# Ordering TensorE score matmuls against VectorE reads of the attention PSUM tensor at the start of each layer's software pipeline

A Trainium2 kernel in raw Bass, reviewed for correctness before it was run.

## The reference

~~~python
import numpy as np
import jax
import jax.numpy as jnp
def _softmax(x, axis=-1):
    return jax.nn.softmax(x, axis=axis)
def _gelu(x):
    return jax.nn.gelu(x, approximate=True)
def _silu(x):
    return jax.nn.silu(x)
def _sigmoid(x):
    return jax.nn.sigmoid(x)
def _layernorm(x, axis=-1, eps=1e-05):
    m = jnp.mean(x, axis=axis, keepdims=True)
    v = jnp.var(x, axis=axis, keepdims=True)
    return (x - m) / jnp.sqrt(v + eps)
def _scatter_add(tgt, idx, src, axis=0):
    return tgt.at[idx].add(src)
def _segment_sum(src, seg, n):
    return jax.ops.segment_sum(src, seg, n)
kernel_name = 'mk_adj_resnorm_d2_adj_r2_57f39b'
def setup_inputs(seed: int=0):
    np.random.seed(seed)
    _w = jnp.asarray
    def _rec_inputs():
        import jax
        import jax.numpy as jnp
        _gk = jax.random.key(seed)
        x = -0.000125 + 0.9999 * jax.random.normal(jax.random.fold_in(_gk, 1), (128, 64, 512), jnp.float32)
        _a = jax.random.bernoulli(jax.random.fold_in(_gk, 2), 0.125, (64, 64))
        adj = _a.astype(jnp.int32)
        return (x, adj)
    x, adj = _rec_inputs()
    def _L0_gnn_setup():
        import jax, jax.numpy as jnp
        import numpy as np
        B, N, E, H = (64, 256, 512, 16)
        DH = E // H
        key = jax.random.key(seed)
        ks = jax.random.split(key, 5)
        x = jax.random.normal(ks[0], (B, N, E), dtype=jnp.float32)
        Wqkv = jax.random.normal(ks[1], (E, 3 * E), dtype=jnp.float32) * 0.02
        bqkv = jnp.zeros((3 * E,), dtype=jnp.float32)
        Wproj = jax.random.normal(ks[2], (E, E), dtype=jnp.float32) * 0.02
        bproj = jnp.zeros((E,), dtype=jnp.float32)
        adj = jax.random.randint(ks[3], (N, N), 0, 2, dtype=jnp.int32)
        return {'x': x, 'Wqkv': Wqkv, 'bqkv': bqkv, 'Wproj': Wproj, 'bproj': bproj, 'adj': adj}
    _L0_gnn_all = _L0_gnn_setup()
    _L0_gnn_in = {k: v for k, v in _L0_gnn_all.items() if k in ('Wqkv', 'bqkv', 'Wproj', 'bproj')}
    del _L0_gnn_all
    def _L1_gnn_setup():
        import jax, jax.numpy as jnp
        import numpy as np
        B, N, E, H = (64, 256, 512, 16)
        DH = E // H
        key = jax.random.key(seed)
        ks = jax.random.split(key, 5)
        x = jax.random.normal(ks[0], (B, N, E), dtype=jnp.float32)
        Wqkv = jax.random.normal(ks[1], (E, 3 * E), dtype=jnp.float32) * 0.02
        bqkv = jnp.zeros((3 * E,), dtype=jnp.float32)
        Wproj = jax.random.normal(ks[2], (E, E), dtype=jnp.float32) * 0.02
        bproj = jnp.zeros((E,), dtype=jnp.float32)
        adj = jax.random.randint(ks[3], (N, N), 0, 2, dtype=jnp.int32)
        return {'x': x, 'Wqkv': Wqkv, 'bqkv': bqkv, 'Wproj': Wproj, 'bproj': bproj, 'adj': adj}
    _L1_gnn_all = _L1_gnn_setup()
    _L1_gnn_in = {k: v for k, v in _L1_gnn_all.items() if k in ('Wqkv', 'bqkv', 'Wproj', 'bproj')}
    del _L1_gnn_all
    return {'x': x, 'adj': adj, 'L0_gnn_Wqkv': _L0_gnn_in['Wqkv'], 'L0_gnn_bqkv': _L0_gnn_in['bqkv'], 'L0_gnn_Wproj': _L0_gnn_in['Wproj'], 'L0_gnn_bproj': _L0_gnn_in['bproj'], 'L1_gnn_Wqkv': _L1_gnn_in['Wqkv'], 'L1_gnn_bqkv': _L1_gnn_in['bqkv'], 'L1_gnn_Wproj': _L1_gnn_in['Wproj'], 'L1_gnn_bproj': _L1_gnn_in['bproj']}
def reference(x, adj, L0_gnn_Wqkv, L0_gnn_bqkv, L0_gnn_Wproj, L0_gnn_bproj, L1_gnn_Wqkv, L1_gnn_bqkv, L1_gnn_Wproj, L1_gnn_bproj):
    import jax
    import jax.numpy as jnp
    def _L0_gnn_ref(x, Wqkv, bqkv, Wproj, bproj, adj):
        import jax, jax.numpy as jnp
        import numpy as np
        B, N, E, H = (64, 256, 512, 16)
        DH = E // H
        b, n, e = x.shape
        h, dh = (H, e // H)
        qkv = (x @ Wqkv + bqkv).reshape(b, n, 3, h, dh)
        qkv = jnp.transpose(qkv, (2, 0, 3, 1, 4))
        q, k, v = (qkv[0], qkv[1], qkv[2])
        mask = adj + jnp.eye(n, dtype=adj.dtype) > 0
        scale = 1.0 / jnp.sqrt(jnp.asarray(dh, dtype=x.dtype))
        scores = jnp.einsum('bhnd,bhmd->bhnm', q, k) * scale
        scores = jnp.where(mask[None, None], scores, jnp.finfo(scores.dtype).min)
        attn = jax.nn.softmax(scores, axis=-1)
        y = jnp.einsum('bhnm,bhmd->bhnd', attn, v)
        y = jnp.transpose(y, (0, 2, 1, 3)).reshape(b, n, e)
        return y @ Wproj + bproj
    def _L1_gnn_ref(x, Wqkv, bqkv, Wproj, bproj, adj):
        import jax, jax.numpy as jnp
        import numpy as np
        B, N, E, H = (64, 256, 512, 16)
        DH = E // H
        b, n, e = x.shape
        h, dh = (H, e // H)
        qkv = (x @ Wqkv + bqkv).reshape(b, n, 3, h, dh)
        qkv = jnp.transpose(qkv, (2, 0, 3, 1, 4))
        q, k, v = (qkv[0], qkv[1], qkv[2])
        mask = adj + jnp.eye(n, dtype=adj.dtype) > 0
        scale = 1.0 / jnp.sqrt(jnp.asarray(dh, dtype=x.dtype))
        scores = jnp.einsum('bhnd,bhmd->bhnm', q, k) * scale
        scores = jnp.where(mask[None, None], scores, jnp.finfo(scores.dtype).min)
        attn = jax.nn.softmax(scores, axis=-1)
        y = jnp.einsum('bhnm,bhmd->bhnd', attn, v)
        y = jnp.transpose(y, (0, 2, 1, 3)).reshape(b, n, e)
        return y @ Wproj + bproj
    x = _layernorm(x + _L0_gnn_ref(x, L0_gnn_Wqkv, L0_gnn_bqkv, L0_gnn_Wproj, L0_gnn_bproj, adj), axis=-1)
    x = _layernorm(x + _L1_gnn_ref(x, L1_gnn_Wqkv, L1_gnn_bqkv, L1_gnn_Wproj, L1_gnn_bproj, adj), axis=-1)
    return x
_drawn_inputs = setup_inputs
def setup_inputs(seed=0):
    import zlib
    import numpy as np
    out = dict(_drawn_inputs(seed))
    spreads = {'L0_gnn_bqkv': (0.0, 0.1),
     'L0_gnn_bproj': (0.0, 0.1),
     'L1_gnn_bqkv': (0.0, 0.1),
     'L1_gnn_bproj': (0.0, 0.1)}
    factors = {}
    for name, (base, spread) in spreads.items():
        noise = np.random.default_rng([zlib.crc32(name.encode()), seed]).standard_normal(out[name].shape)
        drawn = base * np.exp(spread * noise) if base else spread * noise
        out[name] = jnp.asarray(drawn.astype(out[name].dtype))
    for name, factor in factors.items():
        out[name] = (out[name] * factor).astype(out[name].dtype)
    return out
~~~

## The kernel before

This version failed with a data race:

~~~text
PsumBankConflict: PSUM bank conflict (core 0): PE WRITE(att) and the earlier DVE READ(att) both use PSUM bank 4, partitions 0-31, and nothing orders them: the earlier instruction is DVE instruction #18 and engine PE is only synchronized with DVE instructions through #17. Two engines may not access one 2048-byte PSUM bank within the same 32-partition quadrant at the same time, reads included and whether or not their bytes overlap (here partitions 0-127 on DVE and 0-63 on PE): the bank is one single-ported RAM per partition and the hardware does not arbitrate. On trn2 the NEFF runs to completion and NRT reports TRAINIUM_NC_ERROR_TYPE_PSUM_COLLISION (NRT_EXEC_COMPLETED_WITH_ERR, code 1004), a colliding read can return corrupted data and a colliding Activation or DVE write is mostly dropped; measured for every pairing of a PE write, an Activation read or write and a DVE read or write in one block, clean across quadrants and across banks. Order the two with a semaphore wait, or put them on different banks. (neuron-cc's scheduler fences such pairs, in a pass concourse does not run; Tile serializes the accesses to each PSUM bank.)
Prior Instruction I-5428 : DVE TensorTensor wait:S[scores_ready]>=1 out=[dt.float32@probs_set:[[2048, 128], [1, 1024]]] in=[dt.float32@att_set:[[2048, 128], [512, 4], [1, 256]], dt.float32@mask_set:[[64, 128], [0, 4], [0, 4], [1, 64]]] op=AluOpType.add  update:S[masked_done]++1
[cut]
~~~

~~~python
from contextlib import ExitStack
import concourse.bass as bass
import concourse.mybir as mybir
F32 = mybir.dt.float32
F32R = mybir.dt.float32r
I32 = mybir.dt.int32
ALU = mybir.AluOpType
ACT = mybir.ActivationFunctionType
AX_X = mybir.AxisListType.X
P = 128
NODES = 64
E = 512
HEADS = 16
DH = E // HEADS
TOKENS = 128 * NODES
GROUP = 512
STAGES = TOKENS // GROUP
PAIRS = GROUP // P
KT = E // P
BLK = 4
WCOLS = 4 * E
V0, PROJ0 = 2 * E, 3 * E
LAYER_PAIRS = STAGES * PAIRS
EPS = 1e-5
MASKED = -3.0e38
SCALE = float(DH) ** -0.5
UNITS = 12
LANES = 3
def build(nc, x, adj, weights, out):
    ctx = ExitStack()
    with ctx:
        def sb(name, shape, dt=F32):
            return ctx.enter_context(nc.sbuf_tensor(name, shape, dt))
        def sem(name):
            return ctx.enter_context(nc.semaphore(name))
        hidden = nc.dram_tensor("hidden", [TOKENS, E], F32).ap()
        w_hi = sb("w_hi", [P, KT, WCOLS], F32R)
        w_lo = sb("w_lo", [P, KT, WCOLS], F32R)
        w_raw = sb("w_raw", [P, 2, WCOLS])
        bias_qkv = sb("bias_qkv", [P, 12])
        bias_v_wide = sb("bias_v_wide", [P, KT, P])
        bias_out = sb("bias_out", [P, E])
        x_in = sb("x_in", [P, PAIRS, E])
        x_res = sb("x_res", [P, 2, PAIRS, E])
        xT_hi = sb("xT_hi", [P, KT, GROUP], F32R)
        xT_lo = sb("xT_lo", [P, KT, GROUP], F32R)
        qkT = sb("qkT", [P, 2, 8, GROUP])
        v_sel = sb("v_sel", [P, 2, PAIRS, 2, E // 2])
        probs = sb("probs", [P, 2, HEADS * NODES])
        probsT = sb("probsT", [P, 2 * GROUP])
        yT_hi = sb("yT_hi", [P, 2, 2 * P], F32R)
        yT_lo = sb("yT_lo", [P, 2, 2 * P], F32R)
        normed = sb("normed", [P, PAIRS, E])
        row_max = sb("row_max", [P, HEADS])
        row_sum = sb("row_sum", [P, HEADS])
        row_inv = sb("row_inv", [P, HEADS])
        stats = sb("stats", [P, 6])
        mean_var = sb("mean_var", [P, 2, 2])
        var_eps = sb("var_eps", [P, 1])
        rstd = sb("rstd", [P, 2])
        minus_half = sb("minus_half", [P, 1])
        epsilon = sb("epsilon", [P, 1])
        ident = sb("ident", [P, P])
        eye = sb("eye", [P, NODES])
        adj_in = sb("adj_in", [P, NODES], I32)
        mask = sb("mask", [P, NODES])
        acc = ctx.enter_context(nc.psum_tensor("acc", [P, 4, 512], F32))
        att = ctx.enter_context(nc.psum_tensor("att", [P, 4, 512], F32))
        adj_loaded = sem("adj_loaded")
        x_loaded = sem("x_loaded")
        w_loaded = [sem(f"w_loaded{b}") for b in range(2)]
        bias_loaded = sem("bias_loaded")
        stored = [sem(f"stored{b}") for b in range(PAIRS)]
        bias_mixed = sem("bias_mixed")
        xT_ready = sem("xT_ready")
        unit_ready = [sem(f"unit_ready{i}") for i in range(LANES)]
        scores_ready = sem("scores_ready")
        probsT_ready = sem("probsT_ready")
        yT_ready = sem("yT_ready")
        proj_ready = sem("proj_ready")
        attend_begun = sem("attend_begun")
        w_hi_done = sem("w_hi_done")
        xT_hi_done = sem("xT_hi_done")
        unit_saved = [sem(f"unit_saved{i}") for i in range(LANES)]
        exp_done = sem("exp_done")
        probsT_saved = sem("probsT_saved")
        yT_hi_done = sem("yT_hi_done")
        setup = sem("setup")
        wide_done = sem("wide_done")
        w_lo_done = sem("w_lo_done")
        bias_out_done = sem("bias_out_done")
        xT_lo_done = sem("xT_lo_done")
        masked_done = sem("masked_done")
        max_done = sem("max_done")
        shifted_done = sem("shifted_done")
        sum_done = sem("sum_done")
        inv_done = sem("inv_done")
        probs_done = sem("probs_done")
        yT_lo_done = sem("yT_lo_done")
        residual_done = sem("residual_done")
        stats_done = sem("stats_done")
        mean_var_done = sem("mean_var_done")
        aggregate_begun = sem("aggregate_begun")
        normed_done = sem("normed_done")
        zeroed = sem("zeroed")
        consts_done = sem("consts_done")
        x_res_done = sem("x_res_done")
        var_eps_done = sem("var_eps_done")
        rstd_done = sem("rstd_done")
        block = ctx.enter_context(nc.Block())
        def unit_place(u):
            return u % LANES, u // LANES
        def stages(eng, stage):
            stage(0, 0, True, False)
            with eng.Fori(PAIRS, LAYER_PAIRS - 3 * PAIRS + 1, 2 * PAIRS) as n:
                stage(n, 1, False, False)
                stage(n + PAIRS, 0, False, False)
            stage(LAYER_PAIRS - PAIRS, 1, False, True)
        @block.sync
        def _(sp):
            for half in range(2):
                sp.dma_start(adj_in[NODES * half:NODES * (half + 1), :], adj).then_inc(adj_loaded, 16)
            for layer in range(2):
                BASE = layer * LAYER_PAIRS
                wqkv, bqkv, wproj, bproj = weights[layer]
                src = (x if layer == 0 else hidden).rearrange("(t p) e -> p t e", p=P)
                dst = (hidden if layer == 0 else out).rearrange("(t p) e -> p t e", p=P)
                def load_weights(kt):
                    rows = slice(P * kt, P * (kt + 1))
                    sp.dma_start(w_raw[:, kt % 2, 0:PROJ0], wqkv[rows, :]).then_inc(w_loaded[kt % 2], 16)
                    sp.dma_start(w_raw[:, kt % 2, PROJ0:WCOLS], wproj[rows, :]).then_inc(w_loaded[kt % 2], 16)
                if layer:
                    for b in range(PAIRS):
                        sp.wait_ge(stored[b], 16 * STAGES)
                sp.dma_start(x_in[:], src[:, 0:PAIRS, :]).then_inc(x_loaded, 16)
                load_weights(0)
                load_weights(1)
                sp.dma_start(bias_qkv[:], bqkv).then_inc(bias_loaded, 16)
                sp.dma_start(bias_out[:], bproj.partition_broadcast(P)).then_inc(bias_loaded, 16)
                for kt in (2, 3):
                    sp.wait_ge(w_lo_done, 4 * layer + kt - 1)
                    sp.wait_ge(bias_mixed, 4 * layer + kt - 1)
                    load_weights(kt)
                sp.wait_ge(xT_ready, BASE + PAIRS)
                sp.wait_ge(x_res_done, BASE + PAIRS)
                sp.dma_start(x_in[:], src[:, PAIRS:2 * PAIRS, :]).then_inc(x_loaded, 16)
                def stage(n, par, first, last):
                    for p in range(PAIRS):
                        if not (first and p < 2):
                            sp.wait_ge(normed_done, BASE + n + p - 1)
                            sp.dma_start(dst[:, bass.ds(n + p - 2, 1), :],
                                         normed[:, (p + 2) % 4:(p + 2) % 4 + 1, :]).then_inc(stored[(p + 2) % 4], 16)
                        if p == 3 and not last:
                            sp.wait_ge(xT_ready, BASE + n + 2 * PAIRS)
                            sp.wait_ge(x_res_done, BASE + n + 2 * PAIRS)
                            sp.dma_start(x_in[:], src[:, bass.ds(n + 2 * PAIRS, PAIRS), :]).then_inc(x_loaded, 16)
                stage(0, 0, True, False)
                with sp.Fori(PAIRS, LAYER_PAIRS - 5 * PAIRS + 1, 2 * PAIRS) as n:
                    stage(n, 1, False, False)
                    stage(n + PAIRS, 0, False, False)
                stage(LAYER_PAIRS - 3 * PAIRS, 1, False, False)
                stage(LAYER_PAIRS - 2 * PAIRS, 0, False, True)
                stage(LAYER_PAIRS - PAIRS, 1, False, True)
                for pair in (LAYER_PAIRS - 2, LAYER_PAIRS - 1):
                    sp.wait_ge(normed_done, BASE + pair + 1)
                    sp.dma_start(dst[:, pair:pair + 1, :],
                                 normed[:, pair % 4:pair % 4 + 1, :]).then_inc(stored[pair % 4], 16)
            for b in range(PAIRS):
                sp.wait_ge(stored[b], 2 * 16 * STAGES)
        @block.tensor
        def _(pe):
            def transpose_x(n, BASE):
                pe.wait_ge(x_loaded, 4 * (BASE + n) + 16)
                for i in range(LANES):
                    pe.wait_ge(unit_saved[i], BASE + n)
                for ft in range(KT):
                    for t in range(PAIRS):
                        last = nc.tensor.transpose(acc[:, ft, P * t:P * (t + 1)],
                                                   x_in[:, t, P * ft:P * (ft + 1)], ident[:])
                    last.then_inc(xT_ready, 1)
            def unit(u, n, BASE):
                lane, turn = unit_place(u)
                if turn == 0:
                    pe.wait_ge(xT_lo_done, BASE + n + PAIRS)
                else:
                    pe.wait_ge(unit_saved[lane], BASE + n + turn)
                for kt in range(KT):
                    for i, (w, xt) in enumerate(((w_hi, xT_hi), (w_hi, xT_lo), (w_lo, xT_hi))):
                        if u < 8:
                            fixed, moving = w[:, kt, P * u:P * (u + 1)], xt[:, kt, :]
                        else:
                            fixed, moving = xt[:, kt, P * (u - 8):P * (u - 7)], w[:, kt, V0:PROJ0]
                        last = nc.tensor.matmul(acc[:, lane, :], fixed, moving,
                                                start=(kt == 0 and i == 0), stop=(kt == KT - 1 and i == 2))
                last.then_inc(unit_ready[lane], 1)
            def scores(n, p, par, BASE):
                if p == 0:
                    for i in range(LANES):
                        pe.wait_ge(unit_saved[i], BASE + n + PAIRS)
                for blk in range(BLK):
                    for a in range(4):
                        rows = slice(DH * a, DH * (a + 1))
                        for b in range(2):
                            tok = slice(P * p + NODES * b, P * p + NODES * (b + 1))
                            last = nc.tensor.matmul(att[NODES * b:NODES * (b + 1), a, NODES * blk:NODES * (blk + 1)],
                                                    qkT[rows, par, blk, tok], qkT[rows, par, 4 + blk, tok],
                                                    start=True, stop=True)
                last.then_inc(scores_ready, 1)
            def transpose_probs(n, p, drained, BASE):
                pe.wait_ge(probs_done, BASE + n + p)
                if drained:
                    pe.wait_ge(masked_done, BASE + n + p + 1)
                for t in range(8):
                    last = nc.tensor.transpose(att[:, t // 4, P * (t % 4):P * (t % 4 + 1)],
                                               probs[:, (p + 1) % 2, P * t:P * (t + 1)], ident[:])
                last.then_inc(probsT_ready, 1)
            def attend(n, p, par, BASE):
                q = (p + 3) % 4
                vpar = par if p else 1 - par
                pe.wait_ge(probsT_saved, BASE + n + p).then_inc(attend_begun, 1)
                for a in range(4):
                    for j in range(2):
                        for s in range(2):
                            rows = slice(NODES * s, NODES * (s + 1))
                            for b in range(2):
                                last = nc.tensor.matmul(
                                    att[DH * a:DH * (a + 1), 2 + s, P * j + NODES * b:P * j + NODES * (b + 1)],
                                    v_sel[rows, vpar, q, b, P * j + DH * a:P * j + DH * (a + 1)],
                                    probsT[rows, P * (2 * a + j) + NODES * b:P * (2 * a + j) + NODES * (b + 1)],
                                    start=True, stop=True)
                last.then_inc(yT_ready, 1)
            def project(n, p, BASE, after_pair):
                pe.wait_ge(yT_lo_done, BASE + n + p)
                if after_pair:
                    pe.wait_ge(residual_done, BASE + n + p - 1)
                for blk in range(BLK):
                    for i, (w, yt) in enumerate(((w_hi, yT_hi), (w_lo, yT_hi), (w_hi, yT_lo))):
                        last = nc.tensor.matmul(acc[:, 3, :], yt[:, blk % 2, P * (blk // 2):P * (blk // 2 + 1)],
                                                w[:, blk, PROJ0:WCOLS],
                                                start=(blk == 0 and i == 0), stop=(blk == BLK - 1 and i == 2))
                last.then_inc(proj_ready, 1)
            pe.wait_ge(consts_done, 5)
            for layer in range(2):
                BASE = layer * LAYER_PAIRS
                pe.wait_ge(wide_done, layer + 1)
                if layer:
                    pe.wait_ge(residual_done, BASE)
                for kt in range(KT):
                    pe.wait_ge(w_loaded[kt % 2], 32 * (2 * layer + kt // 2 + 1))
                    nc.tensor.matmul(acc[:, 3, :], bias_v_wide[:, kt, :], w_raw[:, kt % 2, PROJ0:WCOLS],
                                     start=(kt == 0), stop=(kt == KT - 1)).then_inc(bias_mixed, 1)
                pe.wait_ge(bias_out_done, layer + 1)
                transpose_x(0, BASE)
                pe.wait_ge(w_lo_done, 4 * (layer + 1))
                for u in range(UNITS):
                    unit(u, 0, BASE)
                def stage(n, par, first, last):
                    if not last:
                        if not first:
                            pe.wait_ge(residual_done, BASE + n - 1)
                        transpose_x(n + PAIRS, BASE)
                    for p in range(PAIRS):
                        before = not (first and p == 0)
                        scores(n, p, par, BASE)
                        if not last:
                            unit(3 * p, n + PAIRS, BASE)
                        if before:
                            transpose_probs(n, p, True, BASE)
                        if not last:
                            unit(3 * p + 1, n + PAIRS, BASE)
                        if before:
                            attend(n, p, par, BASE)
                        if not last:
                            unit(3 * p + 2, n + PAIRS, BASE)
                        if before:
                            project(n, p, BASE, not (first and p == 1))
                stages(pe, stage)
                transpose_probs(LAYER_PAIRS, 0, False, BASE)
                attend(LAYER_PAIRS, 0, 0, BASE)
                project(LAYER_PAIRS, 0, BASE, True)
        @block.scalar
        def _(act):
            def split_x(n, BASE):
                for ft in range(KT):
                    act.wait_ge(xT_ready, BASE + n + ft + 1)
                    nc.scalar.activation(xT_hi[:, ft, :], acc[:, ft, :], ACT.Copy).then_inc(xT_hi_done, 1)
            def save(u, n, par, BASE):
                lane, turn = unit_place(u)
                act.wait_ge(unit_ready[lane], BASE + n + turn + 1)
                if u < 8:
                    nc.scalar.activation(qkT[:, par, u, :], acc[:, lane, :], ACT.Identity,
                                         bias=bias_qkv[:, u:u + 1]).then_inc(unit_saved[lane], 1)
                    return
                for b in range(2):
                    for s in range(2):
                        src = acc[NODES * b:NODES * (b + 1), lane, :].rearrange("t (j s c) -> t s j c", j=2, s=2)
                        dst = v_sel[NODES * s:NODES * (s + 1), par, u - 8, b, :].rearrange("t (j c) -> t j c", j=2)
                        last = nc.scalar.activation(dst, src[:, s, :, :], ACT.Copy)
                last.then_inc(unit_saved[lane], 1)
            def save_probsT(n, p, BASE):
                act.wait_ge(probsT_ready, BASE + n + p)
                nc.scalar.activation(probsT[:].rearrange("t (b c) -> t b c", b=2), att[:, 0:2, :],
                                     ACT.Copy).then_inc(probsT_saved, 1)
            def split_y(n, p, BASE):
                act.wait_ge(yT_ready, BASE + n + p)
                nc.scalar.activation(yT_hi[:], att[:, 2:4, 0:2 * P], ACT.Copy).then_inc(yT_hi_done, 1)
            for layer in range(2):
                BASE = layer * LAYER_PAIRS
                if layer:
                    act.wait_ge(proj_ready, BASE)
                for kt in range(KT):
                    act.wait_ge(w_loaded[kt % 2], 32 * (2 * layer + kt // 2 + 1))
                    nc.scalar.activation(w_hi[:, kt, :], w_raw[:, kt % 2, :], ACT.Copy).then_inc(w_hi_done, 1)
                act.wait_ge(bias_loaded, 32 * (layer + 1))
                split_x(0, BASE)
                for u in range(UNITS):
                    save(u, 0, 0, BASE)
                def stage(n, par, first, last):
                    if not last:
                        split_x(n + PAIRS, BASE)
                    for p in range(PAIRS):
                        before = not (first and p == 0)
                        if not last:
                            save(3 * p, n + PAIRS, 1 - par, BASE)
                        if before:
                            save_probsT(n, p, BASE)
                        act.wait_ge(shifted_done, BASE + n + p + 1)
                        nc.scalar.activation(probs[:, p % 2, :], probs[:, p % 2, :], ACT.Exp,
                                             scale=SCALE).then_inc(exp_done, 1)
                        if not last:
                            save(3 * p + 1, n + PAIRS, 1 - par, BASE)
                        if before:
                            split_y(n, p, BASE)
                        if not last:
                            save(3 * p + 2, n + PAIRS, 1 - par, BASE)
                stages(act, stage)
                save_probsT(LAYER_PAIRS, 0, BASE)
                split_y(LAYER_PAIRS, 0, BASE)
        @block.vector
        def _(dve):
            dve.wait_ge(adj_loaded, 32)
            dve.wait_ge(consts_done, 5)
            nc.vector.tensor_tensor(mask[:], adj_in[:], eye[:], ALU.add).then_inc(setup, 1)
            dve.wait_ge(setup, 1)
            nc.vector.tensor_scalar(mask[:], mask[:], 0.0, 1.0, ALU.is_gt, ALU.subtract).then_inc(setup, 1)
            dve.wait_ge(setup, 2)
            nc.vector.tensor_scalar(mask[:], mask[:], -MASKED, None, ALU.mult).then_inc(setup, 1)
            dve.wait_ge(setup, 3)
            def by_head(ap):
                return ap.unsqueeze(2).broadcast_to([P, HEADS, NODES])
            def split_x(n, BASE):
                for ft in range(KT):
                    dve.wait_ge(xT_hi_done, BASE + n + ft + 1)
                    nc.vector.tensor_tensor(xT_lo[:, ft, :], acc[:, ft, :], xT_hi[:, ft, :].bitcast(F32),
                                            ALU.subtract).then_inc(xT_lo_done, 1)
            def shift_scores(n, p, BASE):
                heads = probs[:, p % 2, :].rearrange("t (h m) -> t h m", h=HEADS)
                dve.wait_ge(scores_ready, BASE + n + p + 1)
                nc.vector.tensor_tensor(
                    probs[:, p % 2, :].rearrange("t (a b m) -> t a b m", a=4, b=BLK),
                    att[:, :, 0:NODES * BLK].rearrange("t a (b m) -> t a b m", b=BLK),
                    mask[:].unsqueeze(1).unsqueeze(1).broadcast_to([P, 4, BLK, NODES]),
                    ALU.add).then_inc(masked_done, 1)
                dve.wait_ge(masked_done, BASE + n + p + 1)
                nc.vector.tensor_reduce(row_max[:], heads, AX_X, ALU.max).then_inc(max_done, 1)
                dve.wait_ge(max_done, BASE + n + p + 1)
                nc.vector.tensor_tensor(heads, heads, by_head(row_max[:]), ALU.subtract).then_inc(shifted_done, 1)
            def normalise_probs(n, p, BASE):
                heads = probs[:, p % 2, :].rearrange("t (h m) -> t h m", h=HEADS)
                dve.wait_ge(exp_done, BASE + n + p + 1)
                nc.vector.tensor_reduce(row_sum[:], heads, AX_X, ALU.add).then_inc(sum_done, 1)
                dve.wait_ge(sum_done, BASE + n + p + 1)
                nc.vector.reciprocal(row_inv[:], row_sum[:]).then_inc(inv_done, 1)
                dve.wait_ge(inv_done, BASE + n + p + 1)
                nc.vector.tensor_tensor(heads, heads, by_head(row_inv[:]), ALU.mult).then_inc(probs_done, 1)
            def split_y(n, p, BASE):
                dve.wait_ge(yT_hi_done, BASE + n + p)
                nc.vector.tensor_tensor(yT_lo[:], att[:, 2:4, 0:2 * P], yT_hi[:].bitcast(F32),
                                        ALU.subtract).then_inc(yT_lo_done, 1)
            def residual(n, p, par, BASE):
                q = (p + 3) % 4
                rpar = par if p else 1 - par
                dve.wait_ge(proj_ready, BASE + n + p)
                dve.wait_ge(x_res_done, BASE + n + p)
                nc.vector.tensor_tensor(x_res[:, rpar, q, :], acc[:, 3, :], x_res[:, rpar, q, :],
                                        ALU.add).then_inc(residual_done, 1)
                dve.wait_ge(residual_done, BASE + n + p)
                nc.vector.bn_stats(stats[:], x_res[:, rpar, q, :]).then_inc(stats_done, 1)
                dve.wait_ge(stats_done, BASE + n + p).then_inc(aggregate_begun, 1)
                nc.vector.bn_aggr(mean_var[:, q % 2, :], stats[:]).then_inc(mean_var_done, 1)
            def normalise(n, p, par, BASE, stored_before):
                q = (p + 2) % 4
                rpar = par if p > 1 else 1 - par
                dve.wait_ge(rstd_done, BASE + n + p - 1)
                if stored_before:
                    dve.wait_ge(stored[q], 4 * (BASE + n) - (0 if p > 1 else 16))
                nc.vector.tensor_scalar(normed[:, q, :], x_res[:, rpar, q, :], mean_var[:, q % 2, 0:1],
                                        rstd[:, q % 2:q % 2 + 1], ALU.subtract, ALU.mult).then_inc(normed_done, 1)
            for layer in range(2):
                BASE = layer * LAYER_PAIRS
                dve.wait_ge(bias_loaded, 32 * (layer + 1))
                nc.vector.tensor_copy(bias_v_wide[:], bias_qkv[:, 8:12].unsqueeze(2).broadcast_to([P, KT, P])).then_inc(wide_done, 1)
                for kt in range(KT):
                    dve.wait_ge(w_hi_done, 4 * layer + kt + 1)
                    nc.vector.tensor_tensor(w_lo[:, kt, :], w_raw[:, kt % 2, :], w_hi[:, kt, :].bitcast(F32),
                                            ALU.subtract).then_inc(w_lo_done, 1)
                dve.wait_ge(bias_mixed, 4 * (layer + 1))
                nc.vector.tensor_tensor(bias_out[:], acc[:, 3, :], bias_out[:], ALU.add).then_inc(bias_out_done, 1)
                split_x(0, BASE)
                def stage(n, par, first, last):
                    if not last:
                        split_x(n + PAIRS, BASE)
                    for p in range(PAIRS):
                        shift_scores(n, p, BASE)
                        if not (first and p < 2):
                            normalise(n, p, par, BASE, not (first and layer == 0))
                        normalise_probs(n, p, BASE)
                        if not (first and p == 0):
                            split_y(n, p, BASE)
                            residual(n, p, par, BASE)
                stages(dve, stage)
                normalise(LAYER_PAIRS, 0, 0, BASE, True)
                split_y(LAYER_PAIRS, 0, BASE)
                residual(LAYER_PAIRS, 0, 0, BASE)
                normalise(LAYER_PAIRS, 1, 0, BASE, True)
        @block.gpsimd
        def _(pool):
            nc.gpsimd.memset(ident[:], 0.0).then_inc(zeroed, 1)
            nc.gpsimd.memset(eye[:], 0.0).then_inc(zeroed, 1)
            nc.gpsimd.memset(minus_half[:], -0.5).then_inc(consts_done, 1)
            nc.gpsimd.memset(epsilon[:], EPS).then_inc(consts_done, 1)
            pool.wait_ge(zeroed, 2)
            nc.gpsimd.affine_select(out=ident[:], in_=ident[:], compare_op=ALU.not_equal, fill=1.0, base=0,
                                    pattern=[[-1, P]], channel_multiplier=1).then_inc(consts_done, 1)
            nc.gpsimd.affine_select(out=eye[:], in_=eye[:], compare_op=ALU.not_equal, fill=1.0, base=0,
                                    pattern=[[-1, NODES]], channel_multiplier=1).then_inc(consts_done, 1)
            pool.wait_ge(consts_done, 4)
            nc.gpsimd.affine_select(out=eye[:], in_=eye[:], compare_op=ALU.not_equal, fill=1.0, base=-NODES,
                                    pattern=[[-1, NODES]], channel_multiplier=1).then_inc(consts_done, 1)
            def add_bias(n, par, BASE, used_before):
                pool.wait_ge(x_loaded, 4 * (BASE + n) + 16)
                for t in range(PAIRS):
                    if used_before:
                        pool.wait_ge(normed_done, BASE + n + t + 1 - 2 * PAIRS)
                    nc.gpsimd.tensor_tensor(x_res[:, par, t, :], x_in[:, t, :], bias_out[:], ALU.add).then_inc(x_res_done, 1)
            def inverse_deviation(n, p, BASE):
                q = (p + 3) % 2
                pool.wait_ge(mean_var_done, BASE + n + p)
                nc.gpsimd.tensor_tensor(var_eps[:], mean_var[:, q, 1:2], epsilon[:], ALU.add).then_inc(var_eps_done, 1)
                pool.wait_ge(var_eps_done, BASE + n + p)
                nc.gpsimd.tensor_tensor(rstd[:, q:q + 1], var_eps[:], minus_half[:], ALU.pow).then_inc(rstd_done, 1)
            for layer in range(2):
                BASE = layer * LAYER_PAIRS
                pool.wait_ge(bias_out_done, layer + 1)
                add_bias(0, 0, BASE, layer > 0)
                def stage(n, par, first, last):
                    for p in range(PAIRS):
                        if p == 2 and not last:
                            add_bias(n + PAIRS, 1 - par, BASE, not first or layer > 0)
                        if not (first and p == 0):
                            inverse_deviation(n, p, BASE)
                stages(pool, stage)
                inverse_deviation(LAYER_PAIRS, 0, BASE)
_WEIGHTS = ["Wqkv", "bqkv", "Wproj", "bproj"]
def kernel(**inputs):
    import numpy as _np
    import concourse.bacc as _bacc
    from concourse import mybir as _mybir
    from concourse.bass_utils import run_bass_kernel_spmd as _run
    nc = _bacc.Bacc("TRN2", target_bir_lowering=False, num_devices=1)
    arrays = {}
    def given(name, shape=None):
        a = _np.asarray(inputs[name])
        a = a.reshape(shape) if shape else a
        if name.endswith("bqkv"):
            a = a.reshape(-1, P).T
        a = _np.ascontiguousarray(a)
        arrays[f"in_{name}"] = a
        return nc.dram_tensor(f"in_{name}", a.shape, _mybir.dt.from_np(a.dtype), kind="ExternalInput").ap()
    x = given("x", (TOKENS, E))
    adj = given("adj")
    weights = [[given(f"L{layer}_gnn_{w}") for w in _WEIGHTS] for layer in range(2)]
    out = nc.dram_tensor("out", (TOKENS, E), F32, kind="ExternalOutput").ap()
    build(nc, x, adj, weights, out)
    r = _run(nc, [arrays], core_ids=[0])
    return _np.asarray(r.results[0]["out"]).reshape(inputs["x"].shape)
~~~

## The change

The kernel runs two graph-attention layers with residual and layernorm in raw Bass. TensorE runs one pair of graphs ahead in the scores, and the four-bank PSUM tensor `att` is shared by scores, transposed probabilities and attention output. The change gives `scores` the `first` flag and makes the second pair of a layer's first stage wait on `masked_done`. Its score matmuls then start only after VectorE has read the first pair's scores. In all later trips the previous trip's `transpose_probs` already carries this ordering.

~~~diff
--- before.py
+++ after.py
@@ -192,12 +192,14 @@
                             fixed, moving = xt[:, kt, P * (u - 8):P * (u - 7)], w[:, kt, V0:PROJ0]
                         last = nc.tensor.matmul(acc[:, lane, :], fixed, moving,
                                                 start=(kt == 0 and i == 0), stop=(kt == KT - 1 and i == 2))
                 last.then_inc(unit_ready[lane], 1)
-            def scores(n, p, par, BASE):
+            def scores(n, p, par, first, BASE):
                 if p == 0:
                     for i in range(LANES):
                         pe.wait_ge(unit_saved[i], BASE + n + PAIRS)
+                if first and p == 1:
+                    pe.wait_ge(masked_done, BASE + 1)
                 for blk in range(BLK):
                     for a in range(4):
                         rows = slice(DH * a, DH * (a + 1))
                         for b in range(2):
@@ -260,9 +262,9 @@
                             pe.wait_ge(residual_done, BASE + n - 1)
                         transpose_x(n + PAIRS, BASE)
                     for p in range(PAIRS):
                         before = not (first and p == 0)
-                        scores(n, p, par, BASE)
+                        scores(n, p, par, first, BASE)
                         if not last:
                             unit(3 * p, n + PAIRS, BASE)
                         if before:
                             transpose_probs(n, p, True, BASE)
~~~

## The check

The check is the build for the chip, then a run in the instruction-level simulator with its race detector on. The run must end, and the outputs must be finite and agree with the reference within bounds. The ways it can end:

A. it passes
B. a data race: two accesses to the same memory (SBUF, PSUM or DRAM) that nothing orders, a PSUM bank conflict among them
C. a semaphore race: a wait that different increments can meet, or an increment or clear that is not ordered with a wait and can change what the wait sees
D. deadlock or hang: instructions wait on each other for ever, whether the build finds the cycle, the simulator stops, or the run times out
E. NaN or inf turns up in an output or on the way
F. wrong values: finite, but they differ from the reference by more than the check allows
G. a read of memory that was never written or still holds another tile's data, or an access out of bounds
H. the build refuses the kernel: no space, an operand or instruction that the hardware rules do not allow, or a check of the builder such as low-precision accumulation
I. the chip stops the program with an error

## The review, before the run

**The reported conflict.** In the first stage `before` is false at p=0, so PE goes from `scores(0,0)` through three units straight to `scores(0,1)`. No `transpose_probs`, `attend` or `project` stands between them. VectorE instruction 18 is the mask add of pair 0: 3 setup, 1 wide, 4 `w_lo`, 1 `bias_out`, 8 `split_x`, then this one. The new `pe.wait_ge(masked_done, BASE + 1)` is met exactly by that instruction, with value 1 in layer 0 and 65 in layer 1. The Trainium skill's page on PSUM says any two engines on one bank and quadrant collide, reads included, so every other sharing needs the same check.

**`att`, later trips.**
- Mask read against `transpose_probs` and `attend` of the same trip: `masked_done >= BASE+n+p+1` precedes both.
- `save_probsT` read of banks 4-5: `attend` waits `probsT_saved`.
- ACT and DVE `split_y` reads of banks 6-7: DVE waits `yT_hi_done`, and `project` waits `yT_lo_done` before the next `scores`.
- Tail, `drained` False: stage 60, p=3 already waited for `masked_done` BASE+64.
- Layer 1 `scores(0,0)`: PE follows the tail `project`, which waited `yT_lo_done` 64.

**`acc`.**
- Banks 0-2: `transpose_x` waits `unit_saved >= BASE+n` on all lanes. Turn 0 waits for all four `xT_lo_done`; later turns wait for the lane's save.
- Bank 3: n-1 projects precede stage n, which matches `residual_done >= BASE+n-1`. `project` waits `BASE+n+p-1`.
- First `project`: the unit waits covered `split_x`. Layer start: `residual_done` BASE and `bias_out_done`.
- ACT and DVE both read each bank in `split_x`, ordered by `xT_hi_done`.

**Deadlock.** The new wait needs DVE to pass `split_x(4)` and see `scores_ready` BASE+1. PE issued both producers earlier, and neither needs pair 1. Pool's `add_bias(n+4)` at p=2 needs `normed_done` n, reached by `normalise(n,1)`. That needs `rstd_done` n from Pool's p=0 trip, which is earlier. SP's load at p=3 waits for events of its own stage. No cycle was found.

**Counts.** The compute loop takes n=4,12,…,52, two stages a trip, plus 0 and 60, giving 16 stages. Every per-pair semaphore rises by 64 per layer, tails included. SP loads reach pair 60 from stage 52. `stored[q] >= 4*(BASE+n)` minus 16 for p<2 equals the previous store in that slot. For tail pair 62 that is 240, the fifteenth store. Each `stored` and `x_loaded` has one DMA in flight; `w_loaded` and `bias_loaded` wait for both of theirs.

**SBUF reuse.**
- `probs` parity: `scores_ready` follows the transpose of pair k-2.
- `qkT` and `v_sel`: V slots are rewritten from p=2, after `attend(n,0)` has read the other parity.
- `x_res`: rewritten after `normed_done` of pair k-8.
- `mean_var` and `rstd`: two slots, ordered through Pool.
- DVE read-after-write pairs have waits, one of the cures that the Trainium skill's page "VectorE: DVE Perf Modes" names.
- `hidden`: re-read after all four `stored` reach 256.

**Values.** Head order (a, blk=2j+s) agrees across scores, transposes, V and projection. `scores` keeps row tile a in bank a, and `attend` keeps row tile s in bank 2+s. The V bias passes through the projection because softmax rows sum to 1. Masked entries stay near -3e38, finite, and the self-edge keeps each maximum real. `att` is fully written before each read.

**Build.** The earlier version reached simulation, and the edit adds one ordinary wait.

Least trust: the handoffs over `att`, since nothing after pair 0's mask add was exercised by the shown failure.

A 0.86, B 0.06, C 0.01, D 0.02, E 0.01, F 0.02, G 0.01, H 0.01, I 0.00.

Forecast: A

## The result

The version passed the check.

## Why

**What the earlier run decides.** The previous version failed with "PE WRITE(att) and the earlier DVE READ(att) both use PSUM bank 4". The DVE instruction printed waits `scores_ready` >= 1 and updates `masked_done`, so it is the mask add of layer 0's pair 0.

The count agrees: three mask setup operations, one `bias_v_wide` copy, four `w_lo`, one `bias_out` and eight `split_x` subtractions make 17. The mask add is number 18. The message says PE was synchronised with DVE only "through #17". That is what `pe.wait_ge(xT_lo_done, BASE + n + PAIRS)` gives in the first unit after `scores(0,0)`, where the wait is for 8.

**Why only that trip was open.** In any trip with `before` true, `transpose_probs` runs `pe.wait_ge(masked_done, BASE + n + p + 1)` after that trip's scores. The next trip's scores follow it in PE order. In the first stage at p=0 `before` is false, so only units stood between `scores(0,0)` and `scores(0,1)`.

**Why the new wait closes it.** `pe.wait_ge(masked_done, BASE + 1)` asks for 1 in layer 0 and 65 in layer 1. Each pair adds one to `masked_done`, 64 per layer, so pair 0's mask add is exactly the increment needed.

Three slips would have broken it; none was run.
- `BASE + 2` would hang. PE would wait in front of `scores(0,1)`, while VectorE's second mask add waits for the `scores_ready` increment that those matmuls give.
- A bare `1` would already be met in layer 1, where the count starts at 64, and the same conflict would return there.
- Waiting on `scores_ready` would order PE only with itself.

**The other sharers of `att`.**
- ScalarE's `save_probsT` reads banks 4-5. `attend` waits `probsT_saved`, so the next scores, and the mask add that waits for them, come later.
- ScalarE and VectorE both read banks 6-7 in `split_y`. `dve.wait_ge(yT_hi_done, BASE + n + p)` orders the two reads.
- `project` waits `yT_lo_done` before the next scores overwrite those banks. The tail's `project` does the same for layer 1's first scores.
- The tail's `transpose_probs` passes `drained` as False. The last trip of stage 60 has already waited for `BASE + 64`.

**`acc` bank 3.** Transposes, projections and the residual read are among those that share it. Before stage n, n-1 projections have been issued, and `pe.wait_ge(residual_done, BASE + n - 1)` matches that number. A smaller count would let `transpose_x` write under the residual read (not run).

**No new cycle.** The mask add of pair 0 needs `split_x` of the next stage and `scores_ready`. PE issues the transposes behind the first and the matmuls behind the second before it reaches the new wait.

**What the evidence does not settle.** One failing and one passing run differ by this wait alone, so layer 0's instance is shown to be needed and the whole to be enough for this check. No run omits only layer 1's instance. No run removes any other wait, so the necessity of each is read from the code.

## On a chip

A simulator pass leaves open how close the outputs come on silicon: the Trainium skill's page "ScalarE: Activation LUTs" measured `Exp` off by up to 165 ULP over inputs in [1, 2), where this kernel's are at most 0, and nothing shown measures the float32r products of the hi/lo split. The ordering rests on semaphore waits in the code; that the chip keeps the same accesses apart has not been run.

## The review in hindsight

The forecast was right. The deciding step was to identify the reported instruction by counting: "3 setup, 1 wide, 4 `w_lo`, 1 `bias_out`, 8 `split_x`, then this one". That placed the conflict in layer 0's one trip where `before` is false. The values "1 in layer 0 and 65 in layer 1" then name pair 0's mask add in each layer.

The review also asked whether the new wait could block its own producer. It answered from program order: "PE issued both producers earlier, and neither needs pair 1". That check catches an added wait that blocks its own producer.

It also checked the other sharings of `att` and `acc` bank 3, including the `drained` False tail and the start of layer 1, and gave a wait for each. Naming the `att` handoffs as least trusted was reasonable, since the earlier run had stopped at the second pair's scores. No flaw in the review affected the outcome.

## What to carry to other kernels

When a software pipeline skips phases in its first trip, list the waits that lived inside the skipped phases and ask what they ordered besides their own data. Here a wait inside `transpose_probs` also protected the next trip's scores, and the first trip that skipped it gave a PSUM bank conflict. For a wait added in repair, count the exact increment it needs in every layer, and confirm that its producer needs nothing, directly or through another engine, that the waiting engine issues after the wait.
